# A change to a kernel

A Trainium2 kernel in raw Bass. Each change is traced through the code before it is run; then its result is given, and at the end why.

## The kernel

This version passes the check below. Parts that the changes do not touch are left out, as marked.

~~~python
from contextlib import ExitStack
import concourse.bass as bass
from concourse import mybir
F32 = mybir.dt.float32
F32R = mybir.dt.float32r
BF16 = mybir.dt.bfloat16
I32 = mybir.dt.int32
U32 = mybir.dt.uint32
ALU = mybir.AluOpType
ACT = mybir.ActivationFunctionType
AX_X = mybir.AxisListType.X
P = 128
EPS = 1e-5
ds = bass.ds
# ... lines 15 to 17 left out
def wait_apart(engine, semaphore, value, passed):
    engine.wait_ge(semaphore, value)
    engine.sem_inc(passed, 1)
def reciprocal_sqrt(pool, out, variance, var_eps, scratch, step, count, done, passed):
    pool.tensor_scalar(var_eps, variance, EPS, None, ALU.add).then_inc(step, 1)
    wait_apart(pool, step, count + 1, passed)
    pool.tensor_scalar(out.bitcast(I32), var_eps.bitcast(I32), -0.5, RSQRT_MAGIC, ALU.mult, ALU.add).then_inc(step, 1)
    n = 2
    for i in range(NEWTON_STEPS):
        wait_apart(pool, step, count + n, passed)
        pool.tensor_tensor(scratch, var_eps, out, ALU.mult).then_inc(step, 1)
        wait_apart(pool, step, count + (n + 1), passed)
        pool.tensor_tensor(scratch, scratch, out, ALU.mult).then_inc(step, 1)
        wait_apart(pool, step, count + (n + 2), passed)
        pool.tensor_scalar(scratch, scratch, -0.5, 1.5, ALU.mult, ALU.add).then_inc(step, 1)
        wait_apart(pool, step, count + (n + 3), passed)
        last = pool.tensor_tensor(out, out, scratch, ALU.mult)
# ... lines 35 to 38 left out
def build_decoder(nc, x, ctx_t, wq_t, bq, wk_t, bk, wv_t, bv, wo_t, bo, slopes,
                  ssm_kernel, ssm_d, router_t, gate_up, down, out):
    B, T, E = x.shape
# ... lines 42 to 44 left out
    EC = E // P
# ... lines 46 to 48 left out
    SH = ssm_kernel.shape[0]
    SD = T // SH
    NE = router_t.shape[1]
    FI = down.shape[1]
    assert TT == 2 and EC == 4 and HPC == 4 and H == 16 and SD == 8 and B % 2 == 0
    x_tiles = x.rearrange("b (t p) e -> p (b t) e", p=P)
    out_tiles = out.rearrange("b (t p) e -> p (b t) e", p=P)
    with ExitStack() as whole:
        def sem(name):
            return whole.enter_context(nc.semaphore(name))
        def sbuf(name, shape, dt=F32, scope=whole):
            return scope.enter_context(nc.sbuf_tensor(name, shape, dt))
        def psum(name, shape, scope):
            return scope.enter_context(nc.psum_tensor(name, shape, F32))
        passed = sem("passed")
# ... lines 64 to 69 left out
        GB = B // 2
        GT = GB * TT
# ... lines 72 to 75 left out
        with ExitStack() as later:
            ctx_g = sbuf("ctx_g", [P, EC, GB * T], scope=later)
            x_res = sbuf("x_res", [P, NT, E], scope=later)
        x1_load = [sem(f"x1_load{g}") for g in range(2)]
        ctx_load = sem("ctx_load")
# ... lines 81 to 84 left out
        kernel_pad = nc.dram_tensor("kernel_pad", [SH, P + E], F32)
# ... lines 86 to 90 left out
        TABLE_ROWS = NE * N_TOK + NE * P
        row_table = nc.dram_tensor("row_table", [TABLE_ROWS, PAIR_ROW], F32)
        xn_rows = nc.dram_tensor("xn_rows", [N_TOK, E], F32)
        with ExitStack() as scope:
            def sb(name, shape, dt=F32):
                return sbuf(name, shape, dt, scope)
# ... lines 97 to 118 left out
            kernel_row = sb("kernel_row", [SH, P + E])
            d_col = sb("d_col", [SH, 1])
# ... lines 121 to 209 left out
            def is_first(k, par, h=0):
                return isinstance(k, int) and k == 0 and par == 0 and h < 2
            def steps(eng, emit):
                emit(0, 0, False, True, True)
                emit(0, 1, True, True, True)
                with eng.Fori(1, B // 2 - 1) as k:
# ... lines 216 to 221 left out
            def _(sp):
                def load_x(k, par):
                    b = batch(k, par)
                    if not (isinstance(k, int) and k == 0):
                        sp.wait_ge(xn_ready, b * TT - TT)
                        sp.wait_ge(bias_added, b * TT - TT)
                    sp.dma_start(x_in[par][:], x_tiles[:, ds(b * TT, TT), :]).then_inc(x_load[par], 16)
                def store_x1(k, par):
                    b = batch(k, par)
                    sp.wait_ge(x1_ready, b * TT + TT)
                    sp.dma_start(x1_tiles[:, ds(b * TT, TT), :], x_mid[par][:]).then_inc(x1_stored[par], 16)
# ... lines 233 to 251 left out
                def stack(k, par, r, q_part):
# ... lines 253 to 255 left out
                    to, parts = (q_stack, (q_hi, q_lo, q_hi)) if q_part else (k_stack, (k_hi, k_hi, k_lo))
                    for n, part in enumerate(parts):
                        sp.dma_start(to[n * DH:n * DH + DH, r, :, :].bitcast(F32),
# ... lines 259 to 279 left out
                for par in range(2):
                    sp.wait_ge(x1_stored[par], GB // 2 * 16)
                sp.wait_ge(free_rows_store, 16)
                sp.dma_start(ctx_g[:], ctx_view[:, :, 0:GB * T]).then_inc(ctx_load, 16)
# ... lines 284 to 290 left out
            def _(pool):
# ... lines 292 to 304 left out
                def add_output_bias(k, par):
# ... lines 306 to 308 left out
                    if not (isinstance(k, int) and k == 0):
                        wait_apart(pool, x1_stored[par], k * 16, passed)
                        wait_apart(pool, x1_stats, b * TT - TT, passed)
                    for tt in range(TT):
                        pool.tensor_tensor(x_mid[par][:, tt, :], x_in[par][:, tt, :], bo_row[:], ALU.add)\
# ... lines 314 to 316 left out
                def widen_inverses(k, par):
# ... lines 318 to 321 left out
                    for tt in range(TT):
                        last = pool.tensor_copy(inv_wide[:, tt, :].rearrange("p (h d) -> p h d", d=DH),
                                                inv_sum[:, tt, :].unsqueeze(2).to_broadcast([P, H, DH]))
# ... lines 325 to 335 left out
                pool.wait_ge(x1_moments, GB)
# ... lines 337 to 339 left out
            def _(pe):
# ... lines 341 to 353 left out
                def q_or_k(k, par, half, c, w, done, inverses_read):
# ... lines 355 to 359 left out
                    elif c == 0:
# ... lines 361 to 369 left out
                def token_rows(rows, w, tt, piece):
                    for e in (2 * piece, 2 * piece + 1):
                        for x_part, w_part in PARTS:
                            last = pe.matmul(ps_proj[:, tt, :], rows[x_part][:, e, tt * P:tt * P + P], w[w_part][:, e, :],
# ... lines 374 to 384 left out
                def spread_inverses(k, par, used_by):
                    pe.wait_ge(inv_wide_ready, batch(k, par) + 1)
                    for half in range(2):
                        if used_by == "x":
                            pe.wait_ge(xt_kept, batch(k, par) * 4 + (2 * 4 + 2 * half + 2))
                        elif used_by == "v":
# ... lines 391 to 442 left out
                def step(k, par, has_before, has_after, has_after_next):
                    b, prev, nxt = batch(k, par), before(k, par), after(k, par)
                    for h in range(H):
                        if h + 2 < H:
                            scores(k, par, h + 2)
                        elif has_after:
# ... lines 449 to 465 left out
                        elif h == 0 and has_before:
# ... lines 467 to 481 left out
                spread_inverses(B // 2 - 1, 1, "rows")
# ... lines 483 to 485 left out
            def _(dve):
# ... lines 487 to 494 left out
                def normalise(k, par, tt):
                    dve.wait_ge(rstd_ready, batch(k, par) + 1)
                    dve.tensor_scalar(xn[:, tt, :], x_in[par][:, tt, :], moments[:, tt, 0:1], rstd[:, tt:tt + 1],
                                      ALU.subtract, ALU.mult).then_inc(xn_ready, 1)
# ... lines 499 to 504 left out
                def keep_q_lo(k, par, half):
                    n = batch(k, par) * (2 * EC) + half * 4
                    for c in range(2):
                        f = 2 * half + c
                        dve.wait_ge(q_kept, n + (2 + c))
                        dve.scalar_tensor_tensor(q_lo[:, f, :], ps_proj[:, half, c * T:c * T + T], bq_col[:, f:f + 1],
                                                 q_hi[:, f, :], ALU.add, ALU.subtract).then_inc(q_kept, 1)
                def keep_k_lo(k, par, half):
                    n = batch(k, par) * (2 * EC) + half * 4
                    for c in range(2):
                        f = 2 * half + c
                        dve.wait_ge(k_kept, n + (2 + c))
                        dve.scalar_tensor_tensor(k_lo[:, f, :], ps_proj[:, half, c * T:c * T + T], bk_col[:, f:f + 1],
                                                 k_hi[:, f, :], ALU.add, ALU.subtract).then_inc(k_kept, 1)
                def head_alibi(k, par, h):
                    if not is_first(k, par, h):
                        dve.wait_ge(max_ready, head(k, par, h) - 1)
                    dve.tensor_scalar(alibi[h % 2][:], dist_neg[:], slope_scaled[:, HEADS[h]:HEADS[h] + 1], None,
                                      ALU.mult).then_inc(alibi_ready, 1)
                def score_max(k, par, h):
# ... lines 525 to 529 left out
                    for tt in range(TT):
                        last = dve.tensor_tensor_reduce(neg_scores[h % 2][:, tt, :], ps_scores[h % 2][:, tt, :],
                                                        alibi[h % 2][:, P - P * tt:P - P * tt + T], -Q_SCALE, 3e38,
                                                        ALU.add, ALU.min, neg_max[par][:, h, tt:tt + 1])
# ... lines 534 to 544 left out
                def normalise_o(k, par):
                    b = batch(k, par)
                    for half in range(2):
                        dve.wait_ge(pv_ready, b * HPC + 2 * half + 2)
                        dve.wait_ge(inv_kept, b * 2 + (half + 1))
                        dve.tensor_tensor(o_norm[:, 2 * half:2 * half + 2, :], ps_o[:, 2 * half:2 * half + 2, :],
                                          inv_b[:, 2 * half:2 * half + 2, :], ALU.mult).then_inc(o_kept, 1)
                def keep_o_lo(k, par):
                    for r in range(HPC):
                        dve.wait_ge(o_hi_kept, batch(k, par) * HPC + (r + 1))
                        dve.scalar_tensor_tensor(o_t[1][:, r, :], o_norm[:, r, :], bv_col[:, r:r + 1], o_t[0][:, r, :],
                                                 ALU.add, ALU.subtract).then_inc(o_lo_kept, 1)
                def add_attention(k, par, tt):
# ... lines 558 to 560 left out
                    dve.tensor_tensor(x_mid[par][:, tt, :], ps_proj[:, tt, :], x_mid[par][:, tt, :],
                                      ALU.add).then_inc(x1_ready, 1)
                def x1_statistics(k, par, tt):
# ... lines 564 to 572 left out
                    dve.tensor_copy(all_moments[:, ds(b * TT, TT), :], x1_moments_of[:]).then_inc(x1_moments, 1)
                def step(k, par, has_before, has_after, has_after_next):
                    prev, nxt = before(k, par), after(k, par)
                    for h in range(H):
                        if h + 1 < H:
                            score_max(k, par, h + 1)
                        elif has_after:
# ... lines 580 to 582 left out
                        elif has_after:
# ... lines 584 to 632 left out
                dve.tensor_scalar(dist_neg[:], dist[:], -1.0, None, ALU.mult).then_inc(alibi_step, 1)
                dve.wait_ge(alibi_step, 2)
                dve.tensor_tensor(dist_neg[:], dist_neg[:], dist[:], ALU.min).then_inc(alibi_step, 1)
                dve.tensor_scalar(slope_scaled[:], slope_row[:], 1 / Q_SCALE, None, ALU.mult).then_inc(alibi_step, 1)
                dve.tensor_tensor(kernel_row[:, P:P + 1], kernel_row[:, P:P + 1], d_col[:],
                                  ALU.add).then_inc(kernel_ready, 2)
# ... lines 639 to 662 left out
            def _(act):
                def keep_t_hi(k, par):
                    for half in range(2):
# ... lines 666 to 668 left out
                        act.activation(xn_t[0][:, 2 * half:2 * half + 2, :], ps_proj[:, half, :], ACT.Copy)\
                            .then_inc(xt_kept, 1)
                def keep_v(k, par, tt):
                    act.wait_ge(v_done, batch(k, par) * TT + (tt + 1))
                    act.activation(v[par][:, tt, :], ps_proj[:, tt, :], ACT.Copy).then_inc(v_kept, 1)
# ... lines 674 to 705 left out
                def keep_probs_t(k, par, h):
# ... lines 707 to 710 left out
                    act.activation(probs_t[h % (2 * HPC)][:], ps_probs_t[h % 2][:], ACT.Copy).then_inc(probs_t_kept[h % 2], 1)
                def keep_inverses(k, par):
                    for half in range(2):
                        act.wait_ge(inv_spread, batch(k, par) * 2 + (half + 1))
                        act.activation(inv_b[:, 2 * half:2 * half + 2, :], ps_proj[:, half, :], ACT.Copy)\
# ... lines 716 to 721 left out
                def step(k, par, has_before, has_after, has_after_next):
                    prev, nxt = before(k, par), after(k, par)
                    for h in range(H):
                        if h == 0 and has_before and H - 1 not in VECTOR_HEADS:
                            keep_probs_t(*prev, H - 1)
                        if h and h - 1 not in VECTOR_HEADS:
                            keep_probs_t(k, par, h - 1)
                        if h + 1 < H:
                            exponentials(k, par, h + 1)
                        elif has_after:
                            exponentials(*nxt, 0)
                        if has_before and h == SPREAD_SLOT:
                            keep_inverses(*prev)
                        if has_before and h == NORM_SLOT:
                            keep_o_hi(*prev)
                        if has_after and h == 0:
                            keep_t_hi(*nxt)
                        for half in range(2):
                            if has_after and h == V_SLOTS[2 * half + 1]:
                                keep_v(*nxt, half)
                            if has_after and h == Q_SLOTS[2 * half + 1]:
                                keep_q_hi(*nxt, half)
                            if has_after and h == K_SLOTS[2 * half + 1]:
                                keep_k_hi(*nxt, half)
                for dst, src in ((bq_col, bq), (bk_col, bk)):
                    act.dma_start(dst[:], src).then_inc(small_load, 16)
                for dst, src in ((bo_row, bo), (slope_row, slopes)):
                    act.dma_start(dst[:], src.partition_broadcast(P)).then_inc(small_load, 16)
                by_quad = bv.rearrange("(c r d) -> c d r", c=EC, r=HPC)
                for c in range(EC):
                    act.dma_start(bv_col[c * DH:c * DH + DH, :], by_quad[c], allow_slow_non_contiguous=True)\
                        .then_inc(small_load, 16)
                act.dma_start(d_col[:], ssm_d.rearrange("(h o) -> h o", o=1)).then_inc(small_load, 16)
                act.dma_start(kernel_row[:, P:], ssm_kernel).then_inc(small_load, 16)
                halves = [(w, half) for w in (wq, wk, wv, wo) for half in range(2)]
                def split_hi(n):
                    w, half = halves[n]
                    act.wait_ge(w_load[n % WEIGHT_BUFS], n // WEIGHT_BUFS * 16 + (EC * 16 if w is wo else 16))
                    act.activation(w[0][:, 2 * half:2 * half + 2, :], w_in[n % WEIGHT_BUFS][:], ACT.Copy)\
                        .then_inc(w_hi_ready, 1)
                split_hi(0)
                split_hi(1)
                keep_t_hi(0, 0)
                split_hi(2)
                split_hi(3)
                act.wait_ge(small_load, 16 * SMALL_LOADS)
                for half in range(2):
                    keep_q_hi(0, 0, half)
                split_hi(4)
                split_hi(5)
                for half in range(2):
                    keep_k_hi(0, 0, half)
                for tt in range(TT):
                    keep_v(0, 0, tt)
                split_hi(6)
                split_hi(7)
                exponentials(0, 0, 0)
                act.wait_ge(w_ready, 8)
                act.wait_ge(free_rows_store, 16)
                act.wait_ge(alibi_step, 4)
                steps(act, step)
                if H - 1 not in VECTOR_HEADS:
                    keep_probs_t(B // 2 - 1, 1, H - 1)
                keep_inverses(B // 2 - 1, 1)
# ... lines 786 to 797 stand in the diff
            sbuf("ctx_g_place", [P, EC, GB * T])
            sbuf("x_res_place", [P, NT, E])
# ... lines 800 to 806 stand in the diff
            c_rstd_step = sem("c_rstd_step")
            c_rstd = sem("c_rstd")
            c_xn = sem("c_xn")
            c_xt_done = sem("c_xt_done")
# ... lines 811 to 817 stand in the diff
            x2_ready = sem("x2_ready")
            x2_stats = sem("x2_stats")
            x2_moments = sem("x2_moments")
# ... lines 821 to 832 stand in the diff
            def _(sp):
                for g in range(2):
                    if g:
                        sp.wait_ge(pairs_ready, SH)
                        sp.dma_start(ctx_g[:], ctx_view[:, :, GB * T:]).then_inc(ctx_load, 16)
                    with sp.Fori(0, SH // TAP_BUFS) as k:
                        for r in range(TAP_BUFS):
                            sp.wait_ge(y_ready, k * TAP_BUFS + (g * SH + r + 1 - TAP_BUFS + Y_START))
                            sp.dma_start(taps[r][:], skewed[ds(k * TAP_BUFS + r, 1), :, :].rearrange("o p c -> p (o c)"))\
# ... lines 842 to 858 stand in the diff
                        form_pairs(g, 0, par)
                    if g == 0:
                        reciprocal_sqrt(pool, all_rstd[:, GT:NT], all_moments[:, GT:NT, 1], var_eps[:, GT:NT],
                                        newton[:, GT:NT], c_rstd_step, 0, c_rstd, passed)
                    with pool.Fori(1, SH // 2) as k:
                        for par in range(2):
                            form_pairs(g, k, par)
                            fold(g, k - 1, par)
                    for par in range(2):
                        fold(g, SH // 2 - 1, par)
                pool.wait_ge(x2_moments, GT)
                reciprocal_sqrt(pool, all_rstd[:, 0:GT], all_moments[:, 0:GT, 1], var_eps[:, 0:GT],
                                newton[:, 0:GT], x2_rstd_step, 0, x2_rstd, passed)
            @block.tensor
            def _(pe):
                pe.sem_inc(y_ready, Y_START)
                pe.sem_inc(c_xt_done, XT_DONE_START)
                def x_transposes(g, k, par):
                    n = k * 2 + (par + g * GB)
                    pe.wait_ge(c_xn, n * TT + TT)
                    pe.wait_ge(c_xt_kept, n + (1 - 2 + XT_START))
                    for c in range(EC):
                        for tt in range(TT):
                            last = pe.transpose(ps_y[par][:, c, tt * P:tt * P + P], xn_g[par][:, tt, c * P:c * P + P],
                                                ident[:])
                    last.then_inc(c_xt_done, 1)
                def convolve(g, k, r):
                    h = k * TAP_BUFS + (r + g * SH)
# ... lines 887 to 897 stand in the diff
                    if g:
                        pe.wait_ge(x2_ready, GT + X2_START)
                    with pe.Fori(0, GB // 2) as k:
                        for par in range(2):
                            x_transposes(g, k, par)
                    pe.wait_ge(c_xt_kept, (g + 1) * GB + XT_START)
                    with pe.Fori(0, SH // TAP_BUFS) as k:
                        for r in range(TAP_BUFS):
                            convolve(g, k, r)
                    pe.wait_ge(z_ready, (g + 1) * SH + Z_START)
                    for t in range(GT):
                        bank = ps_y[t % 8 // EC][:, t % EC, :]
                        pe.wait_ge(x2_ready, g * GT + t + 1 - 8 + X2_START)
                        for c in range(EC):
                            last = pe.transpose(bank[:, c * P:c * P + P], q_g[:, c, t * P:t * P + P], ident[:])
                        last.then_inc(zt_done, 1)
# ... lines 914 to 920 stand in the diff
                            act.wait_ge(c_xt_done, n + 1 + XT_DONE_START)
                            if g:
                                act.wait_ge(zt_done, GT)
                            act.activation(q_g[:, :, ds(k * (2 * T) + par * T, T)], ps_y[par][:, :, 0:T], ACT.Copy)\
# ... lines 925 to 935 stand in the diff
                    n = k * 2 + (par + g * GB)
                    dve.wait_ge(c_xt_done, n + (1 - 2 + XT_DONE_START))
                    for tt in range(TT):
                        t = n * TT + tt
# ... lines 940 to 964 stand in the diff
                    if g:
                        dve.wait_ge(c_rstd, 1)
                    with dve.Fori(0, GB // 2) as k:
                        for par in range(2):
                            normalise(g, k, par)
                    if g:
                        dve.wait_ge(x2_ready, GT + X2_START)
                        for t in range(GT + 1):
                            if t < GT:
                                dve.bn_stats(all_stats[:, t, :], x_res[:, t, :]).then_inc(x2_stats, 1)
                            if t:
                                dve.wait_ge(x2_stats, t)
                                dve.bn_aggr(all_moments[:, t - 1, :], all_stats[:, t - 1, :]).then_inc(x2_moments, 1)
# ... lines 978 to 990 stand in the diff
                        dve.tensor_tensor(x_res[:, n, :], ps_y[t % 8 // EC][:, t % EC, :], x_res[:, n, :],
                                          ALU.add).then_inc(x2_ready, 1)
        BATCH = 4
        N_BATCHES = NT // BATCH
        ROUNDS = N_BATCHES // 2
        RING = 12
        BUFS = 4
        ROW_BUFS = 6
        AHEAD = 5
        ROUTE_OPS = 24
        assert NE == 8 and N_TILES % RING == 0 and N_BATCHES % 2 == 0 and ROUNDS >= 2 and RING % BUFS == RING % ROW_BUFS == 0
        with ExitStack() as scope:
            def sb(name, shape, dt=F32):
                return sbuf(name, shape, dt, scope)
            w_gu_lo = sb("w_gu_lo", [P, NE, EC, 2 * FI], F32R)
            w_gu = (w_gu_hi, w_gu_lo)
            w_router = sb("w_router", [P, EC, NE])
            tile_expert_i = sb("tile_expert_i", [P, N_TILES], I32)
            tile_row_i = sb("tile_row_i", [P, N_TILES], I32)
            tile_wait_i = sb("tile_wait_i", [P, N_TILES], I32)
            def sb_in(part, name, shape, dt=F32):
                return sbuf(name, shape, dt, part)
            with ExitStack() as routing:
                xn_c = [sb_in(routing, f"xn_c{i}", [P, E]) for i in range(2 * BATCH)]
                w_half = [sb_in(routing, f"w_half{i}", [P, 2, 2 * FI]) for i in range(2)]
                xt_c = [sb_in(routing, f"xt_c{i}", [P, EC, P]) for i in range(2)]
                backward_i = sb_in(routing, "backward_i", [P, NE], I32)
                backward = sb_in(routing, "backward", [P, NE])
                first_row_i = sb_in(routing, "first_row_i", [P, NE], I32)
                first_row = sb_in(routing, "first_row", [P, NE])
                pair_i = sb_in(routing, "pair_i", [P, NT, TOP, 2], I32)
                pair = sb_in(routing, "pair", [P, NT, TOP, 2])
                ones_b = sb_in(routing, "ones_b", [P, P], BF16)
                before_b = sb_in(routing, "before_b", [P, P], BF16)
                best = [sb_in(routing, f"best{i}", [P, BATCH]) for i in range(TOP)]
                is_best = sb_in(routing, "is_best", [P, BATCH, NE])
                rest = sb_in(routing, "rest", [P, BATCH, NE])
                which = sb_in(routing, "which", [P, BATCH])
                one_hot = sb_in(routing, "one_hot", [P, BATCH, TOP, NE])
                chosen_b = sb_in(routing, "chosen_b", [P, BATCH, NE], BF16)
                ratio = [sb_in(routing, f"ratio{i}", [P, BATCH]) for i in range(2)]
                ratio_sum = sb_in(routing, "ratio_sum", [P, BATCH])
                place = sb_in(routing, "place", [P, BATCH, NE])
                place_of = sb_in(routing, "place_of", [P, BATCH, TOP, NE])
                position = sb_in(routing, "position", [P, BATCH, TOP])
                batch_sum = sb_in(routing, "batch_sum", [P, NE])
                lane_sum = sb_in(routing, "lane_sum", [P, NE])
                lane_sum_b = sb_in(routing, "lane_sum_b", [P, NE], BF16)
                pair_rows = [sb_in(routing, f"pair_rows{i}", [P, BATCH, TOP, PAIR_ROW]) for i in range(2)]
                dest = [sb_in(routing, f"dest{i}", [P, BATCH, TOP], U32) for i in range(2)]
                tiles_i = sb_in(routing, "tiles_i", [P, NE], I32)
                tiles_f = sb_in(routing, "tiles_f", [P, NE])
                tile_end = sb_in(routing, "tile_end", [P, NE])
                ones_f = sb_in(routing, "ones_f", [P, NE])
                tile_iota_i = sb_in(routing, "tile_iota_i", [P, N_TILES], I32)
                tile_iota = sb_in(routing, "tile_iota", [P, N_TILES])
                turn_i = sb_in(routing, "turn_i", [P, N_TILES], I32)
                turn_f = sb_in(routing, "turn_f", [P, N_TILES])
                new_expert = sb_in(routing, "new_expert", [P, N_TILES])
                tile_past = sb_in(routing, "tile_past", [P, N_TILES, NE])
                tile_expert = sb_in(routing, "tile_expert", [P, N_TILES])
                tile_start = sb_in(routing, "tile_start", [P, N_TILES])
# ... lines 1053 to 1109 left out
            y_ready = sem("y_row_ready")
            y_scattered = [sem(f"y_scattered{i}") for i in range(BUFS)]
            x2_stored = sem("x2_stored")
            NT_START, ST_LO_START, HIDDEN_START, DOWN_START, Y_START, KEPT_START = 2, 2, 2, 2, 2, 1
# ... lines 1114 to 1117 left out
            def row(tile, t):
                return tile[:, ds(t, 1), :].rearrange("p o e -> p (o e)")
            def first_round(k):
                return isinstance(k, int) and k == 0
            def rounds(eng, n, per_round, emit):
                for k in (0, None, n - 1):
                    if k is None and n == 2:
                        pass
                    elif k is None:
                        with eng.Fori(1, n - 1) as k:
# ... lines 1128 to 1148 left out
            def split_lo(eng, half, e):
                lo, hi = [w[:, ds(e, 1), 2 * half:2 * half + 2, :].rearrange("p o c f -> p (o c) f")
# ... lines 1151 to 1158 left out
            def _(sp):
# ... lines 1160 to 1177 left out
                def load_pairs(kk, r, last):
                    n = tile_no(kk, r)
                    if not first_round(kk):
                        wait_apart(sp, y_ready, n + 1 - RING + Y_START, passed)
                        wait_apart(sp, pair_load[r], kk * 16, passed)
                    first = sp.value_load(tile_row_i[0:1, ds(n, 1)], min_val=0, max_val=TABLE_ROWS - P)
                    sp.dma_start(pair_row[r][:], row_table[ds(first, P), :]).then_inc(pair_load[r], 16)
# ... lines 1185 to 1188 left out
            def _(pool):
# ... lines 1190 to 1210 left out
                def scatter_pairs(k, par, last):
                    wait_apart(pool, pair_rows_ready, batch_no(k, par) + 1, passed)
                    for i in range(BATCH):
                        for s in range(TOP):
                            pool.indirect_dma_start(
                                out=row_table[:, :], out_offset=bass.IndirectOffsetOnAxis(ap=dest[par][:, i, s:s + 1], axis=0),
# ... lines 1217 to 1227 left out
                def gather(kk, r):
# ... lines 1229 to 1232 left out
                    pool.indirect_dma_start(
                        out=srow[r % ROW_BUFS][:], out_offset=None, in_=xn_rows[:, :],
                        in_offset=bass.IndirectOffsetOnAxis(ap=take[r][:, 0:1], axis=0), bounds_check=N_TOK - 1,
                        oob_is_err=False).then_inc(row_load[r % ROW_BUFS], 16)
                def tile_step(kk, r, last):
# ... lines 1238 to 1240 left out
                    if one_back:
                        landed = pool.value_load(tile_wait_i[0:1, ds(tile_no(kk, r) - 1, 1)], min_val=16,
                                                 max_val=N_TILES // BUFS * 16)
                    wait_apart(pool, y_ready, tile_no(kk, r) + 1 + Y_START, passed)
# ... lines 1245 to 1248 left out
                    elif r:
                        wait_apart(pool, y_scattered[r - 1], 16, passed)
                    pool.indirect_dma_start(
                        out=out_rows, out_offset=bass.IndirectOffsetOnAxis(ap=back[r][:, 0:1], axis=0),
                        in_=y_row[r % BUFS][:], in_offset=None, bounds_check=N_TOK - 1,
                        oob_is_err=False, compute_op=ALU.add).then_inc(y_scattered[r % BUFS], 16)
# ... lines 1255 to 1262 left out
            def _(pe):
                pe.sem_inc(down_done, DOWN_START)
# ... lines 1265 to 1282 left out
                def rank(k, par):
# ... lines 1284 to 1288 left out
                    pe.matmul(ps_rank[:, 0:cols], ones_b[:], lane_sum_b[:].unsqueeze(1).to_broadcast([P, BATCH, NE]),
                              start=False, stop=True).then_inc(ranked, 1)
                def route_step(k, par, last):
                    for i in range(BATCH):
                        if i + 1 < BATCH:
                            n_transposes(k, par, i + 1)
                        elif not last:
# ... lines 1296 to 1314 left out
                def expert(kk, r):
                    return pe.value_load(tile_expert_i[0:1, ds(tile_no(kk, r), 1)], min_val=0, max_val=NE - 1)
                def gate_and_up(kk, r, e):
# ... lines 1318 to 1320 left out
                    for c in range(EC):
                        for x_part, w_part in ((0, 0), (0, 1), (1, 0)):
                            last = pe.matmul(ps_gu[:, r % 2, :], st[r % 2][x_part][:, c, :],
                                             w_gu[w_part][:, ds(e, 1), c, :].rearrange("p o f -> p (o f)"),
                                             start=(c == 0 and w_part == x_part == 0), stop=(c == EC - 1 and x_part == 1))
                    last.then_inc(gu_done, 1)
                def h_transposes(kk, r):
                    n = tile_no(kk, r)
                    pe.wait_ge(hidden_ready, n + 1 + HIDDEN_START)
                    pe.wait_ge(ht_kept, n + KEPT_START)
# ... lines 1331 to 1333 left out
                def down_rows(kk, r, e):
                    n = tile_no(kk, r)
                    pe.wait_ge(ht_kept, n + 1 + KEPT_START)
                    pe.wait_ge(y_ready, n + 1 - 2 + Y_START)
                    for c in range(FC):
                        last = pe.matmul(ps_down[:, r % 2, :], hidden_t[r % 2][:, c, :],
                                         w_down[:, ds(e, 1), c, :].rearrange("p o f -> p (o f)"),
# ... lines 1341 to 1361 left out
            def _(act):
                act.sem_inc(nt_kept, NT_START)
                act.sem_inc(y_ready, Y_START)
                def split_hi(e):
                    act.wait_ge(x2_stored, e * 16 + 16)
                    for half in range(2):
                        act.wait_ge(w_half_load[half], e * 16 + 16)
                        act.activation(w_gu_hi[:, ds(e, 1), 2 * half:2 * half + 2, :].rearrange("p o c f -> p (o c) f"),
                                       w_half[half][:], ACT.Copy).then_inc(w_gu_hi_ready, 1)
# ... lines 1371 to 1373 left out
                def route_step(k, par, last):
                    for i in range(BATCH):
# ... lines 1376 to 1380 left out
                        act.dma_start(xn_view[:, ds(t, 1), :], xn_c[buf][:].unsqueeze(1)).then_inc(n_stored[buf], 16)
                        act.wait_ge(nt_done, t + 1)
                        act.activation(xt_c[i % 2][:], ps_x[:, i % 2, :], ACT.Copy).then_inc(nt_kept, 1)
# ... lines 1384 to 1392 left out
                def keep_st(kk, r):
                    act.wait_ge(st_done, tile_no(kk, r) + 1)
                    act.activation(st[r % 2][0][:], ps_x[:, r % 2, :], ACT.Copy).then_inc(st_hi_kept, 1)
# ... lines 1396 to 1400 left out
                def weigh(kk, r):
# ... lines 1402 to 1405 left out
                    act.activation(y_row[r % BUFS][:], ps_down[:, r % 2, :], ACT.Copy,
                                   scale=pair_row[r][:, SCORE:SCORE + 1]).then_inc(y_ready, 1)
# ... lines 1408 to 1418 left out
            def _(dve):
                dve.sem_inc(hidden_ready, HIDDEN_START)
                dve.sem_inc(ht_kept, KEPT_START)
                dve.sem_inc(st_lo_kept, ST_LO_START)
                def n_rows(k, par):
                    for i in range(BATCH):
# ... lines 1425 to 1429 left out
                        dve.tensor_scalar(xn_c[buf][:], row(x_res, t), all_moments[:, ds(t, 1), 0], all_rstd[:, ds(t, 1)],
                                          ALU.subtract, ALU.mult).then_inc(n_ready, 1)
                def route_batch(k, par):
# ... lines 1433 to 1438 left out
                    def by_token(tile):
                        return tile[:].unsqueeze(2).to_broadcast([P, BATCH, NE])
                    logit = ps_logit[par][:, 0:BATCH * NE].rearrange("p (t n) -> p t n", n=NE)
                    numbers = backward[:].unsqueeze(1).to_broadcast([P, BATCH, NE])
                    wait_apart(dve, logits_done, b + 1, passed)
                    for s, values in enumerate((logit, rest[:])):
                        chain(dve.tensor_reduce(best[s][:], values, AX_X, ALU.max))
                        chain(dve.tensor_tensor(is_best[:], values, by_token(best[s]), ALU.is_equal))
                        chain(dve.tensor_tensor(is_best[:], is_best[:], numbers, ALU.mult))
                        chain(dve.tensor_reduce(which[:], is_best[:], AX_X, ALU.max))
                        chain(dve.tensor_tensor(one_hot[:, :, s, :], numbers, by_token(which), ALU.is_equal))
                        if s == 0:
                            chain(dve.scalar_tensor_tensor(rest[:], one_hot[:, :, 0, :], -3.0e38, logit, ALU.mult, ALU.add))
                            dve.sem_inc(logits_read, 1)
                    dve.tensor_tensor(chosen_b[:], one_hot[:, :, 0, :], one_hot[:, :, 1, :], ALU.add).then_inc(chosen_ready, 1)
# ... lines 1454 to 1462 left out
                    run(dve.tensor_copy(pair_rows[par][:, :, :, 0:2], pair[:, ds(b * BATCH, BATCH), :, :]))
                    wait_apart(dve, ratio_ready, b + 1, passed)
                    added = run(dve.tensor_scalar(ratio_sum[:], ratio[par][:], 1.0, None, ALU.add))
                    wait_apart(dve, ranked, b + 1, passed)
                    placed = run(dve.tensor_tensor(place[:], ps_rank[:, 0:BATCH * NE].rearrange("p (t n) -> p t n", n=NE),
                                                   first_row[:].unsqueeze(1).to_broadcast([P, BATCH, NE]), ALU.add))
# ... lines 1469 to 1471 left out
                    for s in range(TOP):
                        picked = run(dve.tensor_tensor(place_of[:, :, s, :], place[:], one_hot[:, :, s, :], ALU.mult))
                    need(first_score)
                    run(dve.tensor_tensor(pair_rows[par][:, :, 1, SCORE], ratio[par][:], pair_rows[par][:, :, 0, SCORE],
                                          ALU.mult))
                    need(picked)
                    positioned = run(dve.tensor_reduce(position[:], place_of[:], AX_X, ALU.add))
                    in_batch = run(dve.tensor_reduce(batch_sum[:], chosen_b[:].rearrange("p t n -> p n t"), AX_X, ALU.add))
# ... lines 1480 to 1482 left out
                    in_all = run(dve.tensor_tensor(lane_sum[:], lane_sum[:], batch_sum[:], ALU.add))
                    need(destined)
                    dve.sem_inc(pair_rows_ready, 1)
                    need(in_all)
                    need(run(dve.tensor_copy(lane_sum_b[:], lane_sum[:])))
                    dve.sem_inc(summed, 1)
                    assert steps[0] <= ROUTE_OPS
                    dve.sem_inc(route, ROUTE_OPS - steps[0])
# ... lines 1491 to 1507 left out
                for n, (to, of) in enumerate(((backward, backward_i), (first_row, first_row_i), (pair, pair_i),
                                              (tile_iota, tile_iota_i), (turn_f, turn_i))):
                    dve.tensor_copy(to[:], of[:]).then_inc(const_step, 1)
# ... lines 1511 to 1519 left out
                chain(dve.tensor_scalar(tiles_i[:], ps_count[:, 0:NE], float(P - 1), None, ALU.add))
                chain(dve.tensor_scalar(tiles_i[:], tiles_i[:], 7, None, ALU.arith_shift_right))
                chain(dve.tensor_copy(tiles_f[:], tiles_i[:]))
                chain(dve.tensor_tensor_scan(tile_end[:], ones_f[:], tiles_f[:], 0.0, ALU.mult, ALU.add))
                chain(dve.tensor_tensor(tile_past[:], tile_iota[:].unsqueeze(2).to_broadcast([P, N_TILES, NE]),
                                        tile_end[:].unsqueeze(1).to_broadcast([P, N_TILES, NE]), ALU.is_ge))
                chain(dve.tensor_reduce(tile_expert[:], tile_past[:], AX_X, ALU.add))
                chain(dve.tensor_tensor(tile_past[:], tile_past[:], tiles_f[:].unsqueeze(1).to_broadcast([P, N_TILES, NE]),
                                        ALU.mult))
                chain(dve.tensor_reduce(tile_start[:], tile_past[:], AX_X, ALU.add))
                chain(dve.tensor_tensor(tile_iota[:], tile_iota[:], tile_start[:], ALU.subtract))
                chain(dve.tensor_scalar(tile_iota[:], tile_iota[:], float(P), None, ALU.mult))
                chain(dve.scalar_tensor_tensor(tile_start[:], tile_expert[:], float(N_TOK), tile_iota[:], ALU.mult, ALU.add))
# ... lines 1533 to 1537 left out
                dve.scalar_tensor_tensor(tile_wait_i[:, 0:N_TILES - 1], new_expert[:, 0:N_TILES - 1], 16.0,
                                         turn_f[:, 0:N_TILES - 1], ALU.mult, ALU.add).then_inc(tiles_known, 1)
# ... lines 1540 to 1553 left out
                def gated(kk, r):
                    dve.wait_ge(silu_ready, tile_no(kk, r) + 1)
                    dve.tensor_tensor(hidden[r % 2][:], ps_gu[:, r % 2, FI:2 * FI], silu_g[r % 2][:], ALU.mult)\
# ... lines 1557 to 1575 left out
def kernel(x, ctx_2048, L0_attn_Wq, L0_attn_bq, L0_attn_Wk, L0_attn_bk, L0_attn_Wv, L0_attn_bv,
# ... lines 1577 to 1581 left out
    B, T, E = x.shape
# ... lines 1583 to 1606 left out
~~~

## The check

Each version is built for the chip and then run in the instruction-level simulator with its race detector on. The run must end, and the outputs must be finite and agree with the reference within bounds. A version can fail by a data race, a semaphore race, a deadlock, NaN or inf, wrong values, a read of memory that it has not written, or a refusal by the build. The simulator fills memory that was never written with NaN and refuses most reads of bytes that still belong to an earlier tile. The race detector takes semaphore waits and drains, with what follows from them, as order. Queue order serves between TensorE's matmuls and transposes, except in the row-tile case below; on another engine it does not order a compute instruction's write after an earlier compute instruction's read, whatever the distance. It also counts as data races, when nothing orders them, two engines on one PSUM bank and 32-partition quadrant, reads included; two matmuls from different row tiles of one tiling mode into one bank and quadrant; and two Pool instructions in which different Q7 cores both read or both write the same 16 partitions, the cores being counted from each operand's start partition. A wait on an engine's compute instruction covers its earlier compute instructions. Most reads of SBUF or PSUM bytes last written under another tensor's name are refused, padding included.

## Change 1, to the kernel above

~~~diff
--- before.py
+++ after.py
@@ -786,12 +786,9 @@
                 keep_o_hi(B // 2 - 1, 1)
         PAIRS = SD * (SD + 1) // 2
         TAP_BUFS = 4
-        FOLD = 2
-        def pair_segments():
-            segments = [(0, 0, 0, SD)]
-            for d in range(1, SD // 2):
-                segments += [(d * SD, 0, d, SD - d), (d * SD + SD - d, SD - d, 0, d)]
-            return segments + [(SD // 2 * SD, 0, SD // 2, SD // 2)]
+        HALF = SD // 2
+        ROW = SD + HALF - 1
+        ROWS = HALF * ROW + SD
         with ExitStack() as scope:
             def sb(name, shape, dt=F32):
                 return sbuf(name, shape, dt, scope)
@@ -800,7 +797,10 @@
             q_g = sb("q_g", [P, EC, GB * T])
             taps = [sb(f"taps{i}", [P, E]) for i in range(TAP_BUFS)]
             pairs = [sb(f"pairs{i}", [P, EC, GB, PAIRS]) for i in range(2)]
-            prods = [sb(f"prods{i}", [P, EC, GB, SD, SD]) for i in range(2)]
+            prods = [sb(f"prods{i}", [P, EC * GB, SD, SD]) for i in range(2)]
+            y_rows = [sb(f"y_rows{i}", [P, EC * GB, ROWS]) for i in range(2)]
+            q_ring = [sb(f"q_ring{i}", [P, EC * GB, 2 * SD]) for i in range(2)]
+            ctx_ring = [sb(f"ctx_ring{i}", [P, EC * GB, 2 * SD]) for i in range(2)]
             xn_g = [sb(f"xn_g{i}", [P, TT, E]) for i in range(2)]
             ps_y = [psum(f"ps_y{i}", [P, EC, E], scope) for i in range(2)]
             tap_load = [sem(f"tap_load{i}") for i in range(TAP_BUFS)]
@@ -811,7 +811,10 @@
             c_xt_kept = sem("c_xt_kept")
             pairs_ready = sem("pairs_ready")
             y_ready = sem("y_ready")
+            ctx_ring_ready = sem("ctx_ring_ready")
+            y_kept = sem("y_kept")
             prods_ready = sem("prods_ready")
+            halved = sem("halved")
             folded = sem("folded")
             z_ready = sem("z_ready")
             zt_done = sem("zt_done")
@@ -821,12 +824,19 @@
             x2_rstd_step = sem("x2_rstd_step")
             x2_rstd = sem("x2_rstd")
             Y_START, PRODS_START, XT_START, X2_START = TAP_BUFS, 2, 2, 8
-            Z_START, XT_DONE_START = 2, 2
+            Z_START, XT_DONE_START, KEPT_START = 2, 2, 2
             def by_head(tile):
                 return tile[:, :, :].rearrange("p m (b s i) -> p m b s i", b=GB, s=SH)
             def head_of(tile, h, i, n):
                 v = by_head(tile)[:, :, :, ds(h, 1), i:i + n]
                 return v.rearrange("p m b s i -> p m b (s i)")
+            def by_lane(tile, h):
+                v = tile[:, :, :].rearrange("p m (b s i) -> p (m b) s i", b=GB, s=SH)[:, :, ds(h, 1), :]
+                return v.rearrange("p n s i -> p n (s i)")
+            def turned(tile, n):
+                return bass.AP(tensor=tile, offset=0, ap=[[EC * GB * 2 * SD, P], [2 * SD, EC * GB], [1, n], [1, SD]])
+            def main_rows(tile, n):
+                return bass.AP(tensor=tile, offset=0, ap=[[EC * GB * ROWS, P], [ROWS, EC * GB], [ROW, n], [1, SD]])
             skewed = bass.AP(tensor=kernel_pad, offset=1, ap=[[P + E, SH], [1, P], [1, E]])
             block = scope.enter_context(nc.Block())
             @block.sync
@@ -842,17 +852,25 @@
                                 .then_inc(tap_load[r], 16)
             @block.gpsimd
             def _(pool):
+                pool.sem_inc(z_ready, Z_START)
                 def form_pairs(g, k, par):
                     pool.wait_ge(y_ready, k * 2 + (g * SH + par + 1 - 2 + Y_START))
-                    for col, i, j, n in pair_segments():
-                        last = pool.tensor_tensor(pairs[par][:, :, :, col:col + n],
-                                                  head_of(ctx_g, k * 2 + par, i, n),
-                                                  head_of(ctx_g, k * 2 + par, j, n), ALU.mult)
-                    last.then_inc(pairs_ready, 1)
+                    wait_apart(pool, ctx_ring_ready, k * 2 + (g * SH + par + 1), passed)
+                    own = by_lane(ctx_g, k * 2 + par)
+                    to = pairs[par][:, :, :, :].rearrange("p m b q -> p (m b) q")
+                    pool.tensor_tensor(to[:, :, 0:HALF * SD].rearrange("p n (d i) -> p n d i", i=SD),
+                                       own.unsqueeze(2).to_broadcast([P, EC * GB, HALF, SD]),
+                                       turned(ctx_ring[par], HALF), ALU.mult)
+                    pool.tensor_tensor(to[:, :, HALF * SD:PAIRS], own[:, :, 0:HALF], own[:, :, HALF:SD], ALU.mult)\
+                        .then_inc(pairs_ready, 1)
                 def fold(g, k, par):
-                    wait_apart(pool, prods_ready, k * 2 + (g * SH + par + 1 + PRODS_START), passed)
-                    first = prods[par][:, :, :, :, 0:FOLD]
-                    pool.tensor_tensor(first, first, prods[par][:, :, :, :, SD - FOLD:SD], ALU.add).then_inc(folded, 1)
+                    h = k * 2 + (g * SH + par)
+                    wait_apart(pool, halved, h + 1, passed)
+                    pool.tensor_tensor(prods[par][:, :, 0:2, :], prods[par][:, :, 0:2, :], prods[par][:, :, 2:4, :], ALU.add)\
+                        .then_inc(folded, 1)
+                    wait_apart(pool, folded, h + 1, passed)
+                    pool.tensor_tensor(by_lane(q_g, k * 2 + par), prods[par][:, :, 0, :], prods[par][:, :, 1, :], ALU.add)\
+                        .then_inc(z_ready, 1)
                 for g in range(2):
                     pool.wait_ge(ctx_load, 16 * g + 16)
                     for par in range(2):
@@ -887,11 +905,12 @@
                     par = r % 2
                     pe.wait_ge(pairs_ready, h + 1)
                     pe.wait_ge(tap_load[r], k * 16 + (g * (SH // TAP_BUFS) * 16 + 16))
-                    pe.wait_ge(prods_ready, h + (1 - 2 + PRODS_START))
+                    pe.wait_ge(y_kept, h + (1 - 2 + KEPT_START))
                     for lc in range(EC):
                         for mc in range(lc + 1):
                             block_cols = (lc - mc) * P
-                            last = pe.matmul(ps_y[par][:, lc, 0:GB * PAIRS], taps[r][:, block_cols:block_cols + P],
+                            last = pe.matmul(ps_y[par][:, lc, :].rearrange("p (b q) -> p b q", b=GB)[:, :, 0:PAIRS],
+                                             taps[r][:, block_cols:block_cols + P],
                                              pairs[par][:, mc, :, :], start=(mc == 0), stop=(mc == lc))
                     last.then_inc(y_ready, 1)
                 for g in range(2):
@@ -914,7 +933,34 @@
             @block.scalar
             def _(act):
                 act.sem_inc(c_xt_kept, XT_START)
+                act.sem_inc(y_kept, KEPT_START)
+                def ring_of(to, tile, h):
+                    return act.activation(to[:].rearrange("p n (u i) -> p n u i", u=2),
+                                          by_lane(tile, h).unsqueeze(2).to_broadcast([P, EC * GB, 2, SD]), ACT.Copy)
+                def turn_ctx(g, k, par):
+                    if not (isinstance(k, int) and k == 0):
+                        act.wait_ge(pairs_ready, k * 2 + (g * SH + par - 1))
+                    elif g:
+                        act.wait_ge(pairs_ready, SH)
+                    ring_of(ctx_ring[par], ctx_g, k * 2 + par).then_inc(ctx_ring_ready, 1)
+                def keep_y(g, k, par):
+                    h = k * 2 + (par + g * SH)
+                    act.wait_ge(prods_ready, h + (1 - 2 + PRODS_START))
+                    ring_of(q_ring[par], q_g, k * 2 + par)
+                    act.wait_ge(y_ready, h + (1 + Y_START))
+                    y = ps_y[par][:].rearrange("p c (b q) -> p (c b) q", b=GB)
+                    near = y[:, :, 0:HALF * SD].rearrange("p n (d i) -> p n d i", i=SD)
+                    rows = y_rows[par]
+                    whole_rows = rows[:, :, 0:HALF * ROW].rearrange("p n (d r) -> p n d r", r=ROW)
+                    act.activation(whole_rows[:, :, :, 0:SD], near, ACT.Copy)
+                    act.activation(whole_rows[:, :, 0:HALF - 1, SD:ROW], near[:, :, 1:HALF, SD - HALF + 1:SD], ACT.Copy)
+                    act.activation(rows[:, :, HALF * ROW:ROWS].rearrange("p n (u i) -> p n u i", u=2),
+                                   y[:, :, HALF * SD:PAIRS].unsqueeze(2).to_broadcast([P, EC * GB, 2, HALF]),
+                                   ACT.Copy).then_inc(y_kept, 1)
                 for g in range(2):
+                    act.wait_ge(ctx_load, 16 * g + 16)
+                    for par in range(2):
+                        turn_ctx(g, 0, par)
                     with act.Fori(0, GB // 2) as k:
                         for par in range(2):
                             n = k * 2 + (par + g * GB)
@@ -925,11 +971,16 @@
                                 .then_inc(c_xt_kept, 1)
                     if g == 0:
                         act.dma_start(x_res[:, GT:NT, :], x1_tiles[:, GT:NT, :]).then_inc(x1_load[1], 16)
+                    with act.Fori(0, SH // 2 - 1) as k:
+                        for par in range(2):
+                            keep_y(g, k, par)
+                            turn_ctx(g, k + 1, par)
+                    for par in range(2):
+                        keep_y(g, SH // 2 - 1, par)
             @block.vector
             def _(dve):
                 dve.sem_inc(prods_ready, PRODS_START)
                 dve.sem_inc(x2_ready, X2_START)
-                dve.sem_inc(z_ready, Z_START)
                 def row(tile, t):
                     return tile[:, ds(t, 1), :].rearrange("p o e -> p (o e)")
                 def normalise(g, k, par):
@@ -940,25 +991,21 @@
                         dve.tensor_scalar(xn_g[par][:, tt, :], row(x_res, t), all_moments[:, ds(t, 1), 0], all_rstd[:, ds(t, 1)],
                                           ALU.subtract, ALU.mult).then_inc(c_xn, 1)
                 def multiply(g, k, par):
-                    h, own = k * 2 + (par + g * SH), k * 2 + par
-                    dve.wait_ge(y_ready, h + (1 + Y_START))
+                    h = k * 2 + (par + g * SH)
+                    dve.wait_ge(y_kept, h + (1 + KEPT_START))
                     dve.wait_ge(z_ready, h + (1 - 2 + Z_START))
-                    y = ps_y[par][:, :, 0:GB * PAIRS].rearrange("p c (b q) -> p c b q", b=GB)
-                    for col, i, j, n in pair_segments():
-                        d = col // SD
-                        uses = [(i, j, d)]
-                        if d == SD // 2:
-                            uses += [(j, i, d)]
-                        elif d:
-                            uses += [(j, i, SD // 2 + d)]
-                        for to, q_from, term in uses:
-                            last = dve.tensor_tensor(prods[par][:, :, :, to:to + n, term], y[:, :, :, col:col + n],
-                                                     head_of(q_g, own, q_from, n), ALU.mult)
+                    dve.tensor_tensor(prods[par][:, :, 0:HALF + 1, :], main_rows(y_rows[par], HALF + 1),
+                                      turned(q_ring[par], HALF + 1), ALU.mult)
+                    for e in range(HALF + 1, SD):
+                        d = SD - e
+                        last = dve.tensor_tensor(prods[par][:, :, e, :], y_rows[par][:, :, d * ROW - d:d * ROW - d + SD],
+                                                 q_ring[par][:, :, e:e + SD], ALU.mult)
                     last.then_inc(prods_ready, 1)
-                def add_up(g, k, par):
-                    wait_apart(dve, folded, k * 2 + (par + g * SH + 1), passed)
-                    dve.tensor_reduce(head_of(q_g, k * 2 + par, 0, SD), prods[par][:, :, :, :, 0:SD - FOLD], AX_X,
-                                      ALU.add).then_inc(z_ready, 1)
+                def halve(g, k, par):
+                    h = k * 2 + (par + g * SH)
+                    wait_apart(dve, prods_ready, h + (1 + PRODS_START), passed)
+                    dve.tensor_tensor(prods[par][:, :, 0:HALF, :], prods[par][:, :, 0:HALF, :], prods[par][:, :, HALF:SD, :],
+                                      ALU.add).then_inc(halved, 1)
                 dve.wait_ge(x1_rstd, 1)
                 for g in range(2):
                     dve.wait_ge(x1_load[g], 16)
@@ -978,13 +1025,13 @@
                     dve.wait_ge(c_xt_kept, (g + 1) * GB + XT_START)
                     multiply(g, 0, 0)
                     multiply(g, 0, 1)
-                    add_up(g, 0, 0)
+                    halve(g, 0, 0)
                     with dve.Fori(1, SH // 2) as k:
                         multiply(g, k, 0)
-                        add_up(g, k - 1, 1)
+                        halve(g, k - 1, 1)
                         multiply(g, k, 1)
-                        add_up(g, k, 0)
-                    add_up(g, SH // 2 - 1, 1)
+                        halve(g, k, 0)
+                    halve(g, SH // 2 - 1, 1)
                     for t in range(GT):
                         n = g * GT + t
                         dve.wait_ge(zt_done, n + 1)
~~~

### Trace

1. Hunks in order.
- Constants: `FOLD` and `pair_segments` go; `HALF=4`, `ROW=11`, `ROWS=4*11+8=52` come.
- Buffers: `prods` becomes `[P, EC*GB, 8, 8]` (same bytes). `y_rows`, `q_ring` and `ctx_ring` are new, two each.
- Semaphores: `ctx_ring_ready`, `y_kept`, `halved`; `KEPT_START=2`.
- Helpers: `by_lane`, `turned`, `main_rows`.
- Pool: `z_ready` start, two-op `form_pairs`, two-op `fold` writing `q_g`.
- PE: waits on `y_kept`; output stride is 512/GB instead of 36.
- ACT: `turn_ctx` and `keep_y` with `ring_of`.
- DVE: `multiply` reads `y_rows`/`q_ring`; `halve` replaces `add_up`.

2. Shapes. SH = 256/8 = 32 and PAIRS = 36. B is not printed; GB must divide 512 for the new rearrange, and GB = 8 serves as the example: 32 lanes, PSUM step 64. The matmul writes 8×36 = 288 columns at step 64, the last being 7*64+35 = 483 of 512, inside its bank. Lane merging holds: for `ps_y`, c step 512 = 8*64; for `q_g`, m step 2048 = 8*256. The hand-built APs step one row in dim 0 (32*16 = 512 and 32*52 = 1664), and their later dims stay inside the row: `turned(…,5)` reaches 4+7 = 11 < 16, `main_rows(…,5)` reaches 44+7 = 51 < 52. Legal under the partition rule in the Trainium skill's SBUF page.

3. Space. Growth is 2*6656 + 4*2048 = 21504 bytes per partition in the example. Outer tensors are left out, so no total can be formed.

4. Arithmetic. Column d*8+i holds own[i]*own[(i+d) mod 8] for d = 0..3, and 32..35 hold distance 4, as the removed segments did. For term e = 5, d = 3: the read starts at 3*11-3 = 30. i = 0 gives row 2 offset 8, which holds near[3][5]; the pair (5,0) is wanted: right. i = 3 gives position 33 = near[3][0], pair (0,3): right. For d = 1, position 10 is row 0 offset 10 = near[1][7]: right. Positions 41..43 stay unwritten; is any read? Row 3 is read at 33..40 and 30..37, row 4 at 44..51, so none. The reduction 8→4→2→1 adds every term once.

5. Buffer reuse at h = 2, g = 0. `keep_y` waits `prods_ready >= 3`, start 2, so multiply 0 has ended before `q_ring[0]` and `y_rows[0]` are rewritten. `convolve` waits `y_kept >= 3`, so keep 0 has left `ps_y[0]`. `multiply` waits `z_ready >= 3`, so the second fold op of h = 0 is done with `prods[0]`. At h = 31 the values are 32 in each case, with the same distance of two. `turn_ctx` at k = 1, par = 0 waits `pairs_ready >= 1`: form 0 has read `ctx_ring[0]`. Group 1 restarts at `pairs_ready >= 32`. These close.

6. Does the order deadlock? Pool: form 0, form 1, form 2 (needs ring 3, which follows keep 0 on ACT, which needs y 0). Then fold 0 needs `halved >= 1`, behind multiply 0 and 1, which need keep 0 and 1; keep 1 follows turn 2, whose wait is `pairs_ready >= 1`. Next, multiply 2 needs fold 0 and keep 2; keep 2 needs form 2 and multiply 0. Then halve 1 feeds fold 1. The tail drains likewise. No cycle.

7. The removed readers of `q_g`: DVE formerly read it after `dve.wait_ge(c_xt_kept, (g + 1) * GB + XT_START)`. That wait still stands on DVE, but the first reader is now ACT: `ring_of(q_ring[par], q_g, k * 2 + par)`. Who writes those bytes last? ACT itself, `act.activation(q_g[:, :, ds(...)], ps_y[par]...)` with `.then_inc(c_xt_kept, 1)`. At g = 0, h = 0 the wait before the read is `prods_ready >= 0+1-2+2 = 1`, and DVE's `sem_inc` alone gives 2. It orders nothing after the `q_g` writes.

8. Could an earlier wait cover the writes indirectly? The last batch in the example is n = 7: `act.wait_ge(c_xt_done, n+1+2)` follows PE's `c_xt_kept >= n+1 = 8`, start 2, so six keeps, batches 0..5, are known done. Batches 6 and 7 are not. Does `ring_of` for h = 0 touch them? `by_lane` takes 8 columns of every b, so yes. The `act.wait_ge(y_ready, h + 5)`, which would follow PE's `c_xt_kept >= GB + XT_START`, stands after `ring_of`. Between lies only `act.dma_start(x_res…)` in group 0, which neither waits on `c_xt_kept` nor drains.

9. Does strict FIFO on ScalarE order this? The Trainium skill's VectorE page says that pipeline flush does not make a same-engine read-after-write safe, with a ScalarE accumulator case read stale too, and that a semaphore or one intervening op cures the measured cases. Here the write of batch 7 and the read are neighbouring ACT compute instructions. What the `Fori` exit emits is not shown. Elsewhere the printed code puts a wait between such pairs: `fold` on `folded`, `halve` on `prods_ready`, `bn_aggr` on `x2_stats`.

10. Remaining places. Group 1 repeats step 8: `prods_ready >= 33` was already reached in group 0. From h = 2 on, `keep_y` has passed an earlier `y_ready` wait, so only the first `ring_of` is exposed. `fold` writes slot h of `q_g` after `halved`, itself after `y_kept` h, which covers ACT's read. The single `y_kept` increment covers all earlier ACT compute ops.

11. Forecast: values, slots and counts hold, but the first `ring_of` of each group reads `q_g` columns that ACT wrote just before, with no completion wait. A read-write data race on `q_g` at g = 0, h = 0 is the expected first failure. The doubt is whether the detector credits ACT queue order for a read after a write.

Verdict before the run: it fails with a data race (chance of passing: 27 in 100).

### Result

The version failed with a data race.

~~~text
RaceCondition: Single-core race (core 0)
READ(q_g) without proper synchronization with prior op WRITE(q_g) which is Activation instruction #1035, but this READ is only synchronized with Activation instructions through #1034.
Prior Instruction I-6745 : ACT Activation out=[dt.float32@q_g_set:R[Activation_tmp_6743][[8192, 128], [2048, 4], [1, 256]]] in=[dt.float32@ps_y0_set:[[2048, 128], [512, 4], [1, 256]], 0, 1, 0] func=ActivationFunctionType.Copy  update:S[c_xt_kept]++1
[cut]
~~~

## Why change 1 failed

Another version passed the same check. Against the failing version:

~~~diff
--- before.py
+++ after.py
@@ -971,6 +971,7 @@
                                 .then_inc(c_xt_kept, 1)
                     if g == 0:
                         act.dma_start(x_res[:, GT:NT, :], x1_tiles[:, GT:NT, :]).then_inc(x1_load[1], 16)
+                    act.wait_ge(c_xt_kept, (g + 1) * GB + XT_START)
                     with act.Fori(0, SH // 2 - 1) as k:
                         for par in range(2):
                             keep_y(g, k, par)
~~~

The rule comes from the message: the race detector does not credit ACT queue order for a read after a write. The read of `q_g` counts as synchronised "only" through #1034, while the write is #1035.

`ring_of(q_ring[par], q_g, k * 2 + par)` in `keep_y` is the likely reader. Its row of 8192 = EC*GB*T elements gives GB = 8. In group 0, the last `act.wait_ge(c_xt_done, n + 1 + XT_DONE_START)` at n = 7 follows PE's `c_xt_kept` >= 8. Less the start of 2, that proves six writes, batches 0 to 5. The message's write reads `ps_y0`, hence par 0. Batch 6 is then the first uncovered write, likely #1035. `keep_y` first waits only on `prods_ready` >= 1, met by the initial 2, and its `y_ready` wait stands after the read.

The passing kernel read `q_g` first on DVE, behind `dve.wait_ge(c_xt_kept, (g + 1) * GB + XT_START)`. The repair's `act.wait_ge(c_xt_kept, (g + 1) * GB + XT_START)`, 10 then 18, demands all eight writes: a cure.

Chip harm is unclear. The Trainium skill's VectorE page measured stale same-engine reads, a ScalarE accumulator among them, but not this tensor copy.

The trace in hindsight. Steps 7 and 8 decided it: the first `q_g` reader moved from DVE to ACT, and six of eight writes were proven. Recounted, they hold.

Step 10 is true but understates the cover: "From h = 2 on, keep_y has passed an earlier y_ready wait". That is already so at h = 1, since `keep_y` for h = 0 waits `y_ready` >= 5 before it ends; only the first `ring_of` is exposed, as the step says.

The result settles the doubt of step 11, ACT queue order is not credited, and confirms the assumed GB = 8. That group 1 races too is not run. Step 9 left the `Fori` exit open, and the failure shows that nothing there ordered this pair for the detector.

To carry over. When a change moves the first read of a buffer onto the engine that writes it, check that a wait from which the last write's completion follows, or a drain, stands before that read. A wait kept on the former reader's engine does not by itself serve the new one.
